# A change to a kernel

A Trainium2 kernel in raw Bass. Each change is traced through the code before it is run; then its result is given, and at the end why.

## The inputs

From the reference program:

~~~python
kernel_name = 'mk_adaln_ffn_d1_seqx_r2_9d275b'
~~~

The reference program's inputs, by name, type and shape:

~~~text
x: float32 [16, 512, 512]
fside_16xSxS_0: float32 [16, 512, 512]
cond_64: float32 [16, 64]
mask_BxS_bk0: bool [16, 512]
L0_cond_g_in: float32 [512]
L0_cond_null_attn_bias: float32 [16]
L0_cond_Wq: float32 [512, 1024]
L0_cond_Wkv: float32 [512, 128]
L0_cond_Wo: float32 [1024, 512]
L0_cond_g_out: float32 [512]
L0_ffn_norm_weight: float32 [512]
L0_ffn_router_weight: float32 [16, 512]
L0_ffn_router_bias: float32 [16]
L0_ffn_fc1_weight: float32 [16, 2048, 512]
L0_ffn_fc1_bias: float32 [16, 2048]
L0_ffn_fc2_weight: float32 [16, 512, 2048]
L0_ffn_fc2_bias: float32 [16, 512]
~~~

## The kernel

This version passes the check below. Parts that the changes do not touch are left out, as marked.

~~~python
from contextlib import ExitStack
import concourse.bass as bass
import concourse.mybir as mybir
from concourse.alu_op_type import AluOpType as ALU
F32 = mybir.dt.float32
F32R = mybir.dt.float32r
BF16 = mybir.dt.bfloat16
I32 = mybir.dt.int32
U32 = mybir.dt.uint32
U8 = mybir.dt.uint8
I16 = mybir.dt.int16
U16 = mybir.dt.uint16
ACT = mybir.ActivationFunctionType
AX_X = mybir.AxisListType.X
P = 128
B, S, D = 16, 512, 512
# ... lines 17 to 23 left out
CAP = N // E
# ... lines 25 to 70 left out
def make_lists(nc, ctx, io, keep):
    with ExitStack() as scope:
# ... lines 73 to 90 left out
        with nc.Block() as block:
            @block.sync
            def _(sp):
# ... lines 94 to 102 left out
            def _(pool):
# ... lines 104 to 126 left out
            def _(act):
# ... lines 128 to 142 left out
            def _(dve):
# ... lines 144 to 201 left out
def attend(nc, ctx, io, keep):
    with ExitStack() as scope:
# ... lines 204 to 243 left out
        bank = [scope.enter_context(nc.psum_tensor(f"attend_bank{n}", [P, 512], F32)) for n in range(8)]
# ... lines 245 to 320 left out
        with nc.Block() as block:
            @block.sync
            def _(sp):
# ... lines 324 to 414 left out
            def _(pool):
# ... lines 416 to 550 left out
            def _(act):
# ... lines 552 to 695 left out
            def _(dve):
# ... lines 697 to 923 left out
            def _(pe):
# ... lines 925 to 998 left out
                def keep_going(times, out):
                    for _ in range(times):
                        nc.tensor.transpose(out[:, 0:P], ident[:, :], ident[:, :])
                keep_going(55, bank[1])
                def turn(j, on, upto, edge):
# ... lines 1004 to 1035 left out
                    if on(0):
# ... lines 1037 to 1042 left out
                        if edge and j == 0:
                            keep_going(8, bank[1])
# ... lines 1045 to 1050 left out
                    if is_last(edge, on, -5):
                        keep_going(13, bank[0])
# ... lines 1053 to 1057 left out
                    if is_last(edge, on, -6):
                        keep_going(27, bank[0])
# ... lines 1060 to 1089 left out
                    if on(-6):
# ... lines 1091 to 1094 left out
                        if is_last(edge, on, -6):
                            keep_going(18, bank[0])
# ... lines 1097 to 1150 left out
        with nc.Block() as block:
            @block.sync
            def _(sp):
# ... lines 1154 to 1156 left out
            def _(pool):
# ... lines 1158 to 1160 left out
            def _(act):
# ... lines 1162 to 1164 left out
            def _(dve):
# ... lines 1166 to 1168 left out
            def _(pe):
                for s in cleared[4::5]:
                    pe.sem_clear(s)
def route_and_experts(nc, ctx, io, keep):
    HALF = CAP // 2
# ... lines 1174 to 1189 left out
    with ExitStack() as scope:
# ... lines 1191 to 1200 left out
        w1_lo = sb("w1_lo", [P, 2, 7, 2 * P], F32R)
# ... lines 1202 to 1207 left out
        p1_copy = sb("p1_copy", [P, HALF])
        p5_copy = sb("p5_copy", [P, HALF])
        u2_copy = sb("u2_copy", [P, HALF])
        x_hi = sb("x_hi", [P, 2, 7, 2, HALF], F32R)
        x_lo = sb("x_lo", [P, 2, 7, 2, HALF], F32R)
        x_raw = sb("x_raw", [P, 4, 2, HALF])
# ... lines 1214 to 1245 left out
        b_turn = bank("b_turn")
# ... lines 1247 to 1272 left out
        same_i, same, before = p1_copy[:, 0:P].bitcast(I32), p1_copy[:, P:2 * P], p5_copy[:, 0:P]
# ... lines 1274 to 1278 left out
        b_b11, b_b21, b_b12, b_b22 = b_y[0], b_y[1], b_b, b_turn
# ... lines 1280 to 1295 left out
        first_raw_ready, first_hi, first_lo, weight_step = sem("first_raw_ready"), sem("first_hi"), sem("first_lo"), sem("weight_step")
# ... lines 1297 to 1322 left out
        x_turned, x_raw_ready, t_ready = sem("x_turned"), sem("x_raw_ready"), sem("t_ready")
# ... lines 1324 to 1327 left out
        with nc.Block(no_gpsimd_drain=True) as block:
            @block.sync
            def _(sp):
# ... lines 1331 to 1378 left out
            def _(pool):
                def weight_sums(turn, g, slot):
                    pool.wait_ge(w1_in[slot], (turn + 1) * 16)
                    if not (isinstance(g, int) and g < 2):
                        pool.wait_ge(w1_lo_done, (g - 1) * 2)
                    alone(pool, passed)
                    a21, a11, a12, a22 = [w1_raw[:, slot, n, :] for n in range(4)]
                    s1, s2, s3, s4 = [s_raw[:, slot, n, :] for n in range(4)]
                    nc.gpsimd.tensor_tensor(s1, a21, a22, ALU.add).then_inc(s_done, 1)
                    nc.gpsimd.tensor_tensor(s3, a11, a21, ALU.subtract).then_inc(s_done, 1)
                    pool.wait_ge(s_done, g * 4 + 1)
                    nc.gpsimd.tensor_tensor(s2, s1, a11, ALU.subtract).then_inc(s_done, 1)
                    pool.wait_ge(s_done, g * 4 + 3)
                    nc.gpsimd.tensor_tensor(s4, a12, s2, ALU.subtract).then_inc(s_done, 1)
                def move_list(n):
                    pool.wait_ge(meta_in, n * CT * 16)
                    alone(pool, passed)
                    pool.wait_ge(list_ready, 2 * n)
                    alone(pool, passed)
                    pool.dma_start(ahead[:, :, :].rearrange("p f c -> p (f c)"),
                                   list_i[:, :, :, :].rearrange("a q f c -> a (q f c)").bitcast(U32)).then_inc(list_moved, 16)
                def fetch_meta(n):
                    if isinstance(n, int) and n == 0:
                        pool.wait_ge(meta_out, 16 * L)
                        pool.wait_ge(first_ids_ready, 2)
                    else:
                        pool.wait_ge(list_moved, n * 16)
                        alone(pool, passed)
                        pool.wait_ge(next_ready, 2 * n)
                    alone(pool, passed)
                    for c in range(CT):
                        pool.indirect_dma_start(rows_meta[:, c, :], None, keep["meta_dram"],
                                                bass.IndirectOffsetOnAxis(ahead[:, TOKEN, c:c + 1], 0)).then_inc(meta_in, 16)
                def fetch_rows(n):
                    first = isinstance(n, int) and n == 0
                    if first:
                        pool.wait_ge(first_ids_ready, 1)
                    else:
                        pool.wait_ge(list_moved, n * 16)
                        alone(pool, passed)
                        pool.wait_ge(x_turned, n * KD)
                    alone(pool, passed)
                    for c in range(CT):
                        pool.indirect_dma_start(rows[:, c, :], None, keep["xn_dram"],
                                                bass.IndirectOffsetOnAxis(ahead[:, SOURCE, c:c + 1], 0))\
                            .then_inc(first_rows[c] if first else rows_in, 16)
                def keep_ids(n):
                    nc.gpsimd.tensor_copy(next_ids[:, :], ahead[:, TOKEN, :]).then_inc(next_ready, 1)
                def adopt(n):
                    pool.wait_ge(next_ready, 2 * (n + 1))
                    alone(pool, passed)
                    nc.gpsimd.tensor_copy(ids[:, :], next_ids[:, :]).then_inc(ids_ready, 1)
                    nc.gpsimd.tensor_copy(weight[:, :], next_weight[:, :]).then_inc(weight_ready, 1)
                    pool.wait_ge(weight_ready, n + 1)
                    pool.wait_ge(ids_ready, n + 1)
                    alone(pool, passed)
                def add_rows(n):
                    for c in range(CT):
                        pool.wait_ge(y_scaled, n * CT + c + 1)
                        alone(pool, passed)
                        pool.indirect_dma_start(io["out"], bass.IndirectOffsetOnAxis(ids[:, c:c + 1], 0), y[:, c, :],
                                                None, compute_op=ALU.add).then_inc(y_added, 16)
                pool.iota(same_i, [[1, P]], base=P, channel_multiplier=-1).then_inc(same_int, 1)
                pool.memset(zero, 0.0).then_inc(iota_ready, 1)
                pool.memset(share[:, :], -(CAP + 1.0) / L).then_inc(iota_ready, 1)
                pool.iota(tile_id[:, :], [[1, J], [J, L]], base=0, channel_multiplier=0,
                          allow_small_or_imprecise_dtypes=True).then_inc(iota_ready, 1)
                pool.iota(part_id[:, :], [[1, 1]], base=0, channel_multiplier=1,
                          allow_small_or_imprecise_dtypes=True).then_inc(iota_ready, 1)
                pool.iota(ids_a[:, :], [[1, LA]], base=0, channel_multiplier=0,
                          allow_small_or_imprecise_dtypes=True).then_inc(iota_ready, 1)
                pool.iota(ids_b[:, :], [[2, LB]], base=1 - LB, channel_multiplier=0,
                          allow_small_or_imprecise_dtypes=True).then_inc(iota_ready, 1)
                pool.memset(pos_a[:, E:EP, :], -1.0).then_inc(iota_ready, 1)
                pool.memset(pos_b[:, E:EP, :], 0.0).then_inc(iota_ready, 1)
                pool.wait_ge(same_ready, 1)
                pool.affine_select(out=before, in_=same, compare_op=ALU.is_gt, fill=0.0, base=0,
                                   pattern=[[1, P]], channel_multiplier=-1).then_inc(before_ready, 1)
                pool.memset(spread_to[:, :, :], 1.0).then_inc(spread_ready, 1)
                pool.wait_ge(spread_ready, 1)
                pool.affine_select(out=spread_to[:, :, :], in_=spread_to[:, :, :], compare_op=ALU.is_equal, fill=0.0, base=0,
                                   pattern=[[-1, LB // CT], [1, P]], channel_multiplier=-(LB // CT)).then_inc(spread_ready, 1)
                pool.wait_ge(key_ready, 2)
# ... lines 1462 to 1468 stand in the diff
                weight_sums(1, 3, 1)
                pool.wait_ge(x_copied, 16)
                weight_sums(2, 4, 0)
                move_list(1)
                def of_expert(e):
                    first = isinstance(e, int)
                    fetch_rows(e + 1)
                    if first:
                        weight_sums(2, 5, 1)
                        fetch_meta(1)
                        adopt(0)
                    keep_ids(e + 1)
                    for q in range(4 if first else 3, Q + 2):
                        weight_sums(e * (Q // 2) + (q + 2) // 2, e * Q + (q + 2), q % 2)
                        if q == 7:
                            move_list(e + 2)
                        elif q == 8:
                            fetch_meta(e + 2)
                    add_rows(e)
                    weight_sums(e * (Q // 2) + (Q + 4) // 2, e * Q + (Q + 4), 0)
                    pool.wait_ge(y_added, (e + 1) * CT * 16)
                    adopt(e + 1)
                of_expert(0)
                with pool.Fori(1, E - 1) as e:
                    of_expert(e)
                for q in range(3, Q - 2):
                    weight_sums((E - 1) * (Q // 2) + (q + 2) // 2, (E - 1) * Q + q + 2, q % 2)
                add_rows(E - 1)
                pool.wait_ge(y_added, E * CT * 16)
                pool.wait_ge(meta_in, (E + 1) * CT * 16)
            @block.scalar
            def _(act):
                def split_w1_raw(turn, slot):
                    act.wait_ge(w1_in[slot], (turn + 1) * 16)
                    nc.scalar.activation(w1_hi[:, slot, 0:3, :], w1_raw[:, slot, 1:4, :], ACT.Copy).then_inc(w1_hi_done, 1)
                def split_w1_sums(g, slot):
                    act.wait_ge(s_done, (g + 1) * 4)
                    nc.scalar.activation(w1_hi[:, slot, 3:7, :], s_raw[:, slot, :, :], ACT.Copy)\
                        .then_inc(w1_hi_done, 1)
                def x_copy(n, k, source):
                    first = RAW_B12 if k < 2 else RAW_B22
                    act.wait_ge(x_turned, n * KD + k + 1)
                    nc.scalar.activation(x_raw[:, first:first + 2, k % 2, :],
                                         source[:, :].rearrange("p (b t) -> p b t", t=HALF), ACT.Copy)\
                        .then_inc(x_raw_ready, 1)
                def split_x_raw(n, side):
                    act.wait_ge(x_raw_ready, n * KD)
                    alone(act, passed)
                    nc.scalar.activation(side_of(x_hi, side, slice(B11, T1)),
                                         x_raw[:, RAW_B11:, :, :].rearrange("p b k t -> p (b k t)"), ACT.Copy)\
                        .then_inc(x_hi_ready, 1)
                def split_x_sums(n, side):
                    act.wait_ge(t_ready, (n + 1) * 8)
                    alone(act, passed)
                    nc.scalar.activation(side_of(x_hi, side, slice(T1, T4 + 1)),
                                         y[:, :, :].rearrange("p b n -> p (b n)"), ACT.Copy).then_inc(x_hi_ready, 1)
                def scale_row(n, c):
                    act.wait_ge(weight_ready, n + 1)
                    act.wait_ge(y_based, CT + n * CT + c + 1)
                    nc.scalar.activation(y[:, c, :], y[:, c, :], ACT.Copy, scale=weight[:, c:c + 1]).then_inc(y_scaled, 1)
                def last_bias(c):
                    act.wait_ge(weight_ready, E)
                    act.wait_ge(b2_in, E * 16)
                    nc.scalar.activation(y[:, c, :], b2[:, :], ACT.Copy, scale=weight[:, c:c + 1]).then_inc(bias_weighed, 1)
                def adopt_b1(e):
                    nc.scalar.activation(b1_now[:, :], b1[:, bass.ds(e, 1), :].rearrange("p o f -> p (o f)"), ACT.Copy)\
                        .then_inc(b1_ready, 1)
                def first_split(out, source):
                    nc.scalar.activation(side_of(x_hi, 0, slice(out, out + 1)), source, ACT.Copy).then_inc(first_hi, 1)
                def first_sum_split(out, ready):
                    act.wait_ge(t_ready, ready)
                    first_split(out, y[:, out - T1, :])
                def first_raw(out, source):
                    nc.scalar.activation(x_raw[:, out, :, :].rearrange("p k t -> p (k t)"), source, ACT.Copy)\
                        .then_inc(first_raw_ready, 1)
                def period(e, q, g, turn, ahead=True, begin=(), middle=(), end=()):
                    slot = q % 2
                    act.wait_ge(product_done, g * 7 + 1)
                    nc.scalar.activation(p1_copy[:, :], b_a[:, 0:HALF], ACT.Copy).then_inc(copy_done, 1)
                    for extra in begin:
                        extra()
                    act.wait_ge(product_done, 3 if isinstance(g, int) and g == 0 else g * 7 + 2)
                    nc.scalar.activation(p5_copy[:, :], b_b[:, 0:HALF], ACT.Copy).then_inc(copy_done, 1)
# ... lines 1552 to 1555 left out
                    nc.scalar.activation(u2_copy[:, :], b_a[:, 0:HALF], ACT.Copy).then_inc(copy_done, 1)
# ... lines 1557 to 1570 left out
                    nc.scalar.activation(h[:, 1, HALF:CAP], h[:, 1, HALF:CAP], ACT.Gelu,
                                         bias=b1_now[:, 2 * q + 1:2 * q + 2]).then_inc(gelu_done, 1)
                    act.wait_ge(product_done, g * 7 + 7)
                    nc.scalar.activation(h[:, 1, 0:HALF], b_a[:, 0:HALF], ACT.Gelu,
# ... lines 1575 to 1622 left out
                with act.Fori(0, E - 1) as e:
                    side = act.snap((e + 1) % 2)
                    for q in range(1, Q):
                        middle, end = (), ()
                        if q == 4:
                            middle = (lambda: x_copy(e + 1, 0, b_c),)
                            end = (lambda: x_copy(e + 1, 1, b_turn),)
                        elif q == 5:
                            middle = (lambda: x_copy(e + 1, 2, b_c),)
                            end = (lambda: x_copy(e + 1, 3, b_turn),)
# ... lines 1633 to 1645 left out
            def _(dve):
                def split_w1(g, slot, part):
                    dve.wait_ge(w1_hi_done, g * 2 + part + 1)
                    of, source = ((slice(0, 3), w1_raw[:, slot, 1:4, :]), (slice(3, 7), s_raw[:, slot, :, :]))[part]
                    nc.vector.tensor_tensor(w1_lo[:, slot, of, :], source, f32(w1_hi[:, slot, of, :]), ALU.subtract)\
                        .then_inc(w1_lo_done, 1)
                def digit(of, n, tiles, times):
                    return of[:, bass.ds(n, 1), tiles].rearrange("p o t -> p t o")\
                        .to_broadcast([P, tiles.stop - tiles.start, times])
# ... lines 1655 to 1699 left out
                def name_first():
                    dve.wait_ge(list_summed, 1)
                    nc.vector.tensor_copy(first_x[:, :, :].rearrange("a f b -> a (f b)"), b_turn[0:LA, 0:2 * LB]).then_inc(first_read, 1)
# ... lines 1703 to 1711 left out
                def name(n):
                    dve.wait_ge(list_summed, n + 1)
                    nc.vector.tensor_copy(name_odd[:, :], b_turn[LA:2 * LA, 2 * LB:4 * LB]).then_inc(name_ready, 1)
                    dve.wait_ge(name_ready, 3 * n - 2)
                    nc.vector.tensor_tensor(name_f[:, :], b_turn[0:LA, 0:2 * LB], name_odd[:, :], ALU.add).then_inc(name_ready, 1)
# ... lines 1717 to 1734 left out
                def x_sum(out, k, left, right):
                    nc.vector.tensor_tensor(y[:, out - T1, k * HALF:(k + 1) * HALF], left, right, ALU.subtract)\
                        .then_inc(t_ready, 1)
                def sum_at(n, k):
                    return y[:, n - T1, k * HALF:(k + 1) * HALF]
                def first_sum(out, left, right):
                    nc.vector.tensor_tensor(y[:, out - T1, :], left, right, ALU.subtract).then_inc(t_ready, 2)
                def first_low(out, source, ready):
                    dve.wait_ge(first_hi, ready)
                    nc.vector.tensor_tensor(side_of(x_lo, 0, slice(out, out + 1)), source,
                                            f32(side_of(x_hi, 0, slice(out, out + 1))), ALU.subtract).then_inc(first_lo, 1)
                def x_first(n, k, source):
                    dve.wait_ge(x_raw_ready, (n - 1) * KD + k + 1)
                    x_sum(T1, k, source[:, 0:HALF], x_raw[:, RAW_B11, k, :])
                def x_others(n, k, source):
                    dve.wait_ge(x_raw_ready, (n - 1) * KD + k + 3)
                    x_sum(T3, k, source[:, 0:HALF], x_raw[:, RAW_B12, k, :])
                    dve.wait_ge(t_ready, n * 8 + k + 1)
                    x_sum(T2, k, source[:, 0:HALF], sum_at(T1, k))
                    dve.wait_ge(t_ready, n * 8 + 4 + 3 * k)
                    x_sum(T4, k, source[:, HALF:CAP], sum_at(T2, k))
# ... lines 1756 to 1772 left out
                def period(q, g, ahead=True, middle=(), end=()):
# ... lines 1774 to 1779 left out
                    nc.vector.tensor_tensor(h[:, 0, 0:HALF], p1_copy[:, :], b_c[:, 0:HALF], ALU.add)\
# ... lines 1781 to 1786 left out
                    nc.vector.tensor_tensor(h[:, 0, HALF:CAP], u2_copy[:, :], b_b[:, 0:HALF], ALU.add)\
                        .then_inc(sum_done, 1)
                    dve.wait_ge(product_done, g * 7 + 6)
                    nc.vector.tensor_tensor(h[:, 1, HALF:CAP], p5_copy[:, :], b_a[:, 0:HALF], ALU.add)\
# ... lines 1791 to 1950 left out
                dve.wait_ge(first_raw_ready, 1)
                first_low(B11, raw_b11, 1)
                first_low(B21, b_b21[:, :], 2)
                dve.wait_ge(first_raw_ready, 2)
                first_sum(T1, raw_b12, raw_b11)
                dve.wait_ge(first_raw_ready, 3)
                dve.wait_ge(t_ready, 2)
# ... lines 1958 to 1960 left out
                dve.wait_ge(t_ready, 4)
# ... lines 1962 to 1969 left out
                def of_expert(e, side):
                    first = isinstance(e, int)
                    for q in range(1, Q):
# ... lines 1973 to 1987 left out
                        elif q == 4:
                            middle = (lambda: x_first(e + 1, 0, b_c),)
                            end = (lambda: x_first(e + 1, 1, b_turn),)
                            if first:
                                end += (lambda: hot(e + 2, 2), lambda: hot(e + 2, 3))
                        elif q == 5:
                            middle = (lambda: x_others(e + 1, 0, b_c),)
                            end = (lambda: x_others(e + 1, 1, b_turn),)
# ... lines 1996 to 2013 left out
            def _(pe):
                def make_list(n):
                    first = isinstance(n, int) and n == 0
                    if not first:
                        pe.wait_ge(hot_ready, 4 + n)
                        for t in range(0, NT, 2):
                            last = nc.tensor.matmul(b_turn[0:2 * LA, 0:4 * LB], hot_a[:, t:t + 2, :].rearrange("p t a -> p (t a)"),
                                                    named[:, t:t + 2, :, :].rearrange("p t f b -> p (t f b)"),
                                                    start=(t == 0), stop=(t == NT - 2))
                    for t in range(NT if first else 0):
                        if first and t % (NT // 2) == 0:
                            half = t // (NT // 2) + 1
                            if half == 2:
                                keep_going(6, b_c)
                            pe.wait_ge(hot_ready, 2 * half)
                            pe.wait_ge(first_part, half)
                        last = nc.tensor.matmul(b_turn[0:LA, 0:2 * LB], hot_a[:, t, :],
# ... lines 2031 to 2037 left out
                        last = nc.tensor.transpose(target[:, i * P:(i + 1) * P], rows[:, c, k * P:(k + 1) * P],
                                                   keep["ident"][:, :])
                    last.then_inc(x_turned, 1)
                def product(target, slot, w, side, x, first, last_in):
                    for k in range(2):
                        cols = slice(k * P, (k + 1) * P)
                        left_hi, left_lo = w1_hi[:, slot, w, cols], w1_lo[:, slot, w, cols]
                        right_hi = x_hi[:, bass.ds(side, 1), x, k, :].rearrange("p o t -> p (o t)")
                        right_lo = x_lo[:, bass.ds(side, 1), x, k, :].rearrange("p o t -> p (o t)")
                        for i, (left, right) in enumerate(((left_hi, right_hi), (left_hi, right_lo), (left_lo, right_hi))):
                            last = nc.tensor.matmul(target[:, 0:HALF], left, right, start=first and k == 0 and i == 0,
                                                    stop=last_in and k == 1 and i == 2, skip_group_check=True)
                    last.then_inc(product_done, 1)
                def fc2(e, q, f, c):
                    slot = q % 2
                    if f == 0 and q == 0:
                        pe.wait_ge(y_based, e * CT + c + 1)
                    cols = slice(c * P, (c + 1) * P)
                    last = matmul3(nc, b_y[c][:, :], (h_hi[:, slot, f, cols], h_lo[:, slot, f, cols]),
                                   (w2_hi[:, slot, f * D:(f + 1) * D], w2_lo[:, slot, f * D:(f + 1) * D]),
                                   q == 0 and f == 0, q == Q - 1 and f == 1)
                    if f == 1 and c == CT - 1:
                        last.then_inc(fc2_done, 1)
                    elif f == 1 and q == Q - 1:
                        last.then_inc(y_ready, 1)
                def fc2_first(e, q, g):
                    pe.wait_ge(w2_lo_done, g + 1)
                    pe.wait_ge(h_lo_done, g * 2 + 1)
                    fc2(e, q, 0, 0)
                    pe.wait_ge(h_lo_done, g * 2 + 2)
                    fc2(e, q, 1, 0)
                def period(e, q, g, side, rows=None, after_c0=None, after_p4=None, turned=None):
                    slot = q % 2
                    if rows is not None:
                        pe.wait_ge(gelu_done, g * 3)
                    if q == 0:
                        pe.wait_ge(x_lo_ready, (e - 1) * 2 + 1)
                    pe.wait_ge(w1_lo_done, g * 2 + 1)
                    product(b_a, slot, A11, side, B11, True, False)
                    if q == 0:
                        pe.wait_ge(x_lo_ready, (e - 1) * 2 + 2)
                    pe.wait_ge(w1_lo_done, g * 2 + 2)
                    product(b_b, slot, S1, side, T1, True, False)
                    if turned is not None:
                        turned()
                    product(b_c, slot, A12, side, B21, True, True)
                    if rows is not None:
                        fc2_first(rows[0], rows[1], g - 1)
                    pe.wait_ge(copy_done, g * 3 + 1)
                    product(b_a, slot, S2, side, T2, False, False)
                    if rows is not None:
                        fc2(*rows, 0, 1)
                    if after_c0 is not None:
                        after_c0()
                    pe.wait_ge(copy_done, g * 3 + 2)
                    product(b_b, slot, S4, side, B22, False, True)
                    pe.wait_ge(copy_done, g * 3 + 3)
                    product(b_a, slot, S3, side, T3, False, False)
                    if rows is not None:
                        fc2(*rows, 1, 1)
                        fc2(*rows, 0, 2)
                    pe.wait_ge(sum_done, g * 3 + 3)
                    product(b_a, slot, A22, side, T4, False, True)
                    if after_p4 is not None:
                        after_p4()
                    if rows is not None:
                        fc2(*rows, 1, 2)
                        fc2(*rows, 0, 3)
                        fc2(*rows, 1, 3)
                def turn_next(n, k, g):
                    if k % 2 == 0:
                        pe.wait_ge(sum_done, g * 3 + 1)
                    elif k == 1:
                        pe.wait_ge(list_ready, 2 * n)
                    else:
                        pe.wait_ge(t_ready, n * 8 + 2)
                    turn(n, k, b_c if k % 2 == 0 else b_turn)
                def list_after(n):
                    pe.wait_ge(t_ready, n * 8)
                    make_list(n)
# ... lines 2118 to 2123 stand in the diff
                        pe.wait_ge(lg_ready, j // 4 + 1)
                    last = nc.tensor.transpose(b_val[j // 4][:, (j % 4) * P:(j % 4 + 1) * P],
                                               lg[:, j * P:(j + 1) * P], keep["ident"][:, :])
                    if j % 4 == 3:
                        last.then_inc(val_turned, 1)
                pe.wait_ge(same_ready, 3)
                keep_going(16, b_turn)
                for n in range(ROUNDS):
                    pe.wait_ge(counted_a, 2 * (n + 1))
                    nc.tensor.matmul(b_met[:, 0:4], same_h, count_a[:, :], start=True, stop=False)
                    pe.wait_ge(counted_d, 2 * (n + 1))
                    nc.tensor.matmul(b_met[:, 0:4], same_r, count_d[:, :], start=False, stop=True).then_inc(summed, 1)
                    if n < ROUNDS - 1:
                        keep_going(11, b_turn)
                pe.wait_ge(before_ready, 1)
                pe.wait_ge(iota_ready, 8)
                nc.tensor.matmul(b_gt[:, 0:1], same, share[:, :], start=True, stop=False)
                nc.tensor.matmul(b_eq[:, 0:1], same, share[:, :], start=True, stop=False)
                keep_going(12, b_turn)
                pe.wait_ge(gt_ranked, 1)
                nc.tensor.matmul(b_gt[:, 0:1], before, rank_g[:, W - 1:W], start=False, stop=True).then_inc(gt_summed, 1)
                nc.tensor.matmul(b_eq[:, 0:1], same, rank_g[:, W - 1:W], start=False, stop=False)
                keep_going(8, b_turn)
                pe.wait_ge(eq_ranked, 1)
                nc.tensor.matmul(b_eq[:, 0:1], before, rank_e[:, W - 1:W], start=False, stop=True).then_inc(eq_summed, 1)
                keep_going(2, b_turn)
                pe.wait_ge(flag_ready, 1)
                for j in range(J):
                    nc.tensor.matmul(b_pos[j // 4][:, (j % 4) * P:(j % 4 + 1) * P], flag_g[:, j * P:(j + 1) * P],
                                     ident_r, start=j % 4 == 0, stop=False, skip_group_check=True)
                keep_going(3, b_turn)
                for j in range(J):
                    if j % 4 == 0:
                        pe.wait_ge(flag_ready, j // 4 + 2)
                    last = nc.tensor.matmul(b_pos[j // 4][:, (j % 4) * P:(j % 4 + 1) * P], flag_e[:, j * P:(j + 1) * P],
                                            ident_r, start=False, stop=j % 4 == 3, skip_group_check=True)
                    if j % 4 == 3:
                        last.then_inc(pos_turned, 1)
                pe.sem_inc(fc2_done, 1)
                keep_going(18, b_c)
                make_list(0)
                pe.wait_ge(spread_ready, 2)
                pe.wait_ge(first_read, 1)
                for n in range(LB // CT):
                    last = nc.tensor.matmul(b_spread[:, 0:2 * CT], spread_to[:, n, :], first_x[:, :, n * CT:(n + 1) * CT],
                                            start=n == 0, stop=n == LB // CT - 1)
                last.then_inc(first_spread, 1)
                keep_going(24, b_c)
                for c in range(CT):
                    if c > 0:
                        keep_going(3, b_c)
                    pe.wait_ge(first_rows[c], 16)
                    for k in range(KD):
                        target = ((b_b11, b_b21), (b_b12, b_b22))[c // 2][k // 2]
                        at = (k % 2) * HALF + (c % 2) * P
                        last = nc.tensor.transpose(target[:, at:at + P], rows[:, c, k * P:(k + 1) * P], keep["ident"][:, :])
                        if c % 2 == 1 and k % 2 == 1:
                            last.then_inc(x_turned, 1)
                pe.wait_ge(w1_lo_done, 1)
                pe.wait_ge(first_lo, 1)
# ... lines 2184 to 2192 stand in the diff
                pe.wait_ge(copy_done, 2)
                pe.wait_ge(first_lo, 5)
                product(b_b, 0, S4, 0, B22, False, True)
# ... lines 2196 to 2201 stand in the diff
                def of_expert(e, side, next_side):
                    first = isinstance(e, int)
                    for q in range(1, Q):
                        after_c0, after_p4, turned = None, None, None
                        if first and q == 2:
                            after_c0 = lambda: make_list(1)
                        elif q in (4, 5):
                            after_c0 = lambda: turn_next(e + 1, (q - 4) * 2, e * Q + q)
                            if q == 5:
                                turned = lambda: pe.wait_ge(t_ready, (e + 1) * 8 + 1)
                            after_p4 = lambda: turn_next(e + 1, (q - 4) * 2 + 1, e * Q + q)
                        elif q == 6:
                            after_c0 = lambda: list_after(e + 2)
                            turned = lambda: pe.wait_ge(t_ready, (e + 1) * 8 + 5)
                        period(e, q, e * Q + q, side, (e, q - 1), after_c0, after_p4, turned)
                    period(e + 1, 0, e * Q + Q, next_side, (e, Q - 1))
                of_expert(0, 0, 1)
                with pe.Fori(1, E - 1) as e:
                    of_expert(e, pe.snap(e % 2), pe.snap((e + 1) % 2))
                for q in range(1, Q):
                    period(E - 1, q, (E - 1) * Q + q, (E - 1) % 2, (E - 1, q - 1))
                fc2_first(E - 1, Q - 1, G - 1)
                for c in range(1, CT):
                    for f in range(2):
                        fc2(E - 1, Q - 1, f, c)
def program(nc, io):
    ctx = ExitStack()
    with ctx:
        def sb(name, shape, dt=F32):
            return ctx.enter_context(nc.sbuf_tensor(name, shape, dt))
        keep = {
            "ident": sb("ident", [P, P]),
            "logits": sb("logits", [P, NT + 1, E]),
            "unseen": sb("unseen_tiles", [P, NT]),
            "xn_filled": ctx.enter_context(nc.semaphore("xn_filled")),
            "xn_dram": nc.dram_tensor("xn_dram", [(NT + 1) * P, D], F32).ap(),
            "meta_dram": nc.dram_tensor("meta_dram", [N, E], F32).ap(),
            "weight_dram": nc.dram_tensor("weight_dram", [4 * KO, P], F32).ap(),
            "kl_dram": nc.dram_tensor("kl_dram", [NPAIR, KCOLS], I32).ap(),
        }
        with ExitStack() as scope:
            def sa(name, shape, dt=F32):
                return scope.enter_context(nc.sbuf_tensor(name, shape, dt))
            keep |= {
                "half": sa("half", [P, 1]),
                "causal": sa("causal", [P, 2, P]),
                "hidden": sa("hidden", [P, NT + 1, P], BF16),
                "has_key": sa("has_key", [P, NT]),
                "kl": sa("kl_row", [1, NPAIR * KCOLS], I32),
                "wq_hi": sa("wq_hi", [P, KD, H * DH], F32R), "wq_lo": sa("wq_lo", [P, KD, H * DH], F32R),
                "wkv_hi": sa("wkv_hi", [P, KD, 3 * DH], F32R), "wkv_lo": sa("wkv_lo", [P, KD, 3 * DH], F32R),
                "wo_hi": sa("wo_hi", [P, KO, D], F32R), "wo_lo": sa("wo_lo", [P, KO, D], F32R),
                "null_k": sa("null_k_row", [P, DH]), "null_bias": sa("null_bias_row", [P, H]),
                "g_out": sa("g_out_row", [P, D]), "norm_w": sa("norm_w_row", [P, D]),
                "router_b": sa("router_b_row", [P, E]), "router_wT": sa("router_wT_sb", [P, KD, E]),
                "kl_i": sa("kl_i", [P, 2, KCOLS], I32), "kl_f": sa("kl_f", [P, 2, KCOLS]),
                "hit": sa("hit", [P, 2]), "g_col": sa("g_col", [P, KD]),
                "bias": sa("bias", [P, H, P]), "sc": sa("sc", [P, H, P]), "spread_w": sa("spread_w", [P, 2, KO, P]),
                "rows": sa("rows_y_xn", [P, 2, D]),
                "hi_done": scope.enter_context(nc.semaphore("hi_done")),
                "lo_done": scope.enter_context(nc.semaphore("lo_done")),
                "lists_done": scope.enter_context(nc.semaphore("lists_done")),
                "const_in": scope.enter_context(nc.semaphore("const_in")),
                "consts_ready": scope.enter_context(nc.semaphore("consts_ready")),
                "setup_step": scope.enter_context(nc.semaphore("setup_step")),
                "raw_in": [scope.enter_context(nc.semaphore(n)) for n in ("wkv_in", "wq_in")],
            }
            weights = keep["rows"][:, :, :].rearrange("p a d -> p (a d)")
            keep["wkv_raw"] = weights[:, 0:KD * 3 * DH].rearrange("p (k n) -> p k n", k=KD)
            keep["wq_raw"] = [keep[name][:, :, :].rearrange("p h j -> p (h j)").rearrange("p (k n) -> p k n", k=KD // 2)
                              for name in ("bias", "sc")]
            lists = keep["spread_w"][:, :, :, :].rearrange("p w g q -> p (w g q)").rearrange("p (n k) -> p n k", k=NT * QT)
            keep |= {name: lists[:, n, :] for n, name in enumerate(
                ("rank_k", "pairs", "key_tile", "bias_tile", "off_diag", "query_tile", "carry", "junk"))}
            keep["signals"] = {}
            for at, (name, n) in enumerate(ATTEND_SIGNALS.items()):
                holder = scope if at < CLEARED else ctx
                keep["signals"][name] = [holder.enter_context(nc.semaphore(f"attend_{name}{k}")) for k in range(n)]
            make_lists(nc, ctx, io, keep)
            attend(nc, ctx, io, keep)
        route_and_experts(nc, ctx, io, keep)
def kernel(x, fside_16xSxS_0, cond_64, mask_BxS_bk0, L0_cond_g_in, L0_cond_null_attn_bias, L0_cond_Wq,
           L0_cond_Wkv, L0_cond_Wo, L0_cond_g_out, L0_ffn_norm_weight, L0_ffn_router_weight,
# ... lines 2285 to 2322 left out
~~~

## The check

Each version is built for the chip and then run in the instruction-level simulator with its race detector on. The run must end, and the outputs must be finite and agree with the reference within bounds. A version can fail by a data race, a semaphore race, a deadlock, NaN or inf, wrong values, a read of memory that it has not written, or a refusal by the build. The simulator fills memory that was never written with NaN and refuses most reads of bytes that still belong to an earlier tile.

## Change 1, to the kernel above

~~~diff
--- before.py
+++ after.py
@@ -1462,7 +1462,7 @@
                 weight_sums(0, 0, 0)
                 weight_sums(0, 1, 1)
                 fetch_rows(0)
-                pool.wait_ge(t_ready, 8)
+                pool.wait_ge(first_lo, 7)
                 weight_sums(1, 2, 0)
                 fetch_meta(0)
                 keep_ids(0)
@@ -2118,6 +2118,9 @@
                 def keep_going(times, out):
                     for _ in range(times):
                         nc.tensor.matmul(out[:, 0:3 * P], same_r, whole, start=True, stop=True)
+                def stay_warm(times):
+                    for _ in range(times):
+                        nc.tensor.matmul(b_turn[:, 0:HALF], w1_lo[:, 0, 0, 0:P], w1_lo[:, 0, 0, :], start=True, stop=True)
                 whole = h_lo[:, 0, 0, 0:3 * P]
                 for j in range(J):
                     if j % 4 == 0:
@@ -2184,9 +2187,13 @@
                 product(b_a, 0, A11, 0, B11, True, False)
                 pe.wait_ge(first_lo, 2)
                 product(b_c, 0, A12, 0, B21, True, True)
+                pe.wait_ge(first_raw_ready, 3)
+                stay_warm(8)
                 pe.wait_ge(w1_lo_done, 2)
                 pe.wait_ge(first_lo, 3)
                 product(b_b, 0, S1, 0, T1, True, False)
+                pe.wait_ge(first_hi, 5)
+                stay_warm(5)
                 pe.wait_ge(copy_done, 1)
                 pe.wait_ge(first_lo, 4)
                 product(b_a, 0, S2, 0, T2, False, False)
@@ -2196,6 +2203,7 @@
                 pe.wait_ge(copy_done, 3)
                 pe.wait_ge(first_lo, 6)
                 product(b_a, 0, S3, 0, T3, False, False)
+                stay_warm(4)
                 pe.wait_ge(sum_done, 3)
                 pe.wait_ge(first_lo, 7)
                 product(b_a, 0, A22, 0, T4, False, True)
~~~

### Trace

1. The hunks in order.
   - Pool: the wait before `weight_sums(1, 2, 0)` changes from `t_ready` 8 to `first_lo` 7.
   - PE: new helper `stay_warm`, a closed F32R matmul into `b_turn[:, 0:HALF]` reading `w1_lo[:, 0, 0, ...]`.
   - PE after the A12 product: wait `first_raw_ready` 3, then eight `stay_warm`.
   - PE after the S1 product: wait `first_hi` 5, then five.
   - PE after the S3 product: four more, with no new wait.

2. Pool gate: is anything ordered by `t_ready` 8 lost? The first round makes T1 to T4, each `first_sum` adding 2, so 8 means all four sums are written. `first_lo` counts seven low parts, the seventh wanted by `product(b_a, 0, A22, 0, T4, False, True)`. Its low part is source minus high part: the T4 sum on DVE, `first_sum_split` on ACT behind `t_ready`, then `first_low` behind `first_hi`. Reaching 7 therefore implies all the sums, and the new gate is later than the old.

3. Can Pool then wait for ever? Before the gate it has issued `weight_sums(0, 0, 0)`, `weight_sums(0, 1, 1)` and `fetch_rows(0)`, which supply the first weights and rows. The seventh low part would have to need `s_done` beyond 8, `meta_in` or `next_ready`. PE needs `first_lo`, `w1_lo_done` up to 2, `copy_done` and `sum_done` for turn 0, and with this change also `first_raw_ready` 3 and `first_hi` 5. The middle of the DVE start-up is left out, but no printed line links a low part to group 2 or the metadata.

4. Helper shapes: four `c` tiles of 128 in `CAP` give `CAP` = 512 and `HALF` = 256. Stationary is [128,128], moving [128,256], output [128,256] fp32, 1 KiB in one bank. Both operands are F32R in SBUF at the same partitions, and TensorE writes PSUM. Legal.

5. Who writes `w1_lo[:, 0, 0, :]`? `split_w1` part 0 fills entries 0:3 and raises `w1_lo_done`; `pe.wait_ge(w1_lo_done, 1)` stands before the first product. All 256 columns are written by then.

6. Could group 2 overwrite slot 0 under the last four matmuls? Part 0 writes entries 0:3 together. Entry 2 is A22, read by the seventh product, after `stay_warm(4)`. A rewrite safe for that product follows its completion, and the Trainium skill's TensorE page says matmuls start and end in program order. The warmers are covered with it.

7. Is `b_turn` free at `stay_warm(8)`? It is `b_b22`, filled by the transposes with `c` = 2, 3 and `k` = 2, 3. Its earlier list reading was closed by `pe.wait_ge(first_read, 1)`. What reads it afterwards? ACT's `first_raw` copies blocks to `x_raw`. DVE uses `raw_b11` after count 1 and `raw_b12` after count 2, and waits for 3 before the later sums; B21 is read straight from `b_b21`. The third copy is thus most plausibly B22, and PE waits for exactly it. Completion of that ACT instruction orders its read.

8. Might another reader remain, such as the high split of B22 or a T2/T3 sum taking `b_b22` directly? Those calls are in left-out lines. The DVE wait for the third copy points to `raw_b22` as source for the sums; the ACT source is not shown. This remains unresolved, with no printed line showing a direct read.

9. Is `first_hi` 5 reachable at its new place? By product order the fifth split is B22. PE has finished products 1 to 3, so ACT can pass `product_done` 1 and 3, make copies 1 and 2, and run its `begin` extras. A cycle needs split 5 behind `product_done` 4, the S2 product. B22's split depends on no product, and low part 5 is wanted straight after S2; a later place is unlikely, though unseen.

10. Accumulation: `b_a` stays open across the later warmers, and `b_b` across the second and third groups. The PSUM page limits `start` clearing to the written 2 KiB bank, here `b_turn`, so those partial sums keep their bits. No product counter moves, since the warmers carry no increment.

11. Later use of `b_turn`: `make_list(1)` in q = 2 starts afresh at `t == 0` on the same engine, followed by `name` behind `list_summed`. The garbage is never read. The last four warmers find no new reader, since x turning for the next expert comes at q = 4.

12. Forecast: a pass is expected. The riskiest access is the first `stay_warm(8)` write over `b_b22`, closed by `pe.wait_ge(first_raw_ready, 3)`. If a hidden split reads that bank directly, a data race would come first; a cycle on `first_hi` 5 is less likely.

Verdict before the run: it passes the check (chance of passing: 74 in 100).

### Result

The version passed the check. It also gave the right result on a Trainium2 chip.

## Why change 1 passed

A near version failed with a data race:

~~~text
RaceCondition: Single-core race (core 0)
WRITE(experts_h_lo) without proper synchronization with prior op READ(experts_h_lo) which is PE instruction #2933, but this WRITE is only synchronized with PE instructions through #2922.
Prior Instruction I-10746 :  PE Matmult out=[dt.float32@experts_b_turn_set:[[512, 128], [1, 384]]] in=[dt.float32r@experts_h_lo_set:[[2048, 128], [1, 384]], dt.float32r@experts_h_lo_set:[[2048, 128], [1, 128]]] start_tensor_calc=True stop_tensor_calc=True tile_size=(128, 128) tile_position=(0, 0) 
[cut]
~~~

From that version to this one:

~~~diff
--- before.py
+++ after.py
@@ -2119,4 +2119,7 @@
                     for _ in range(times):
                         nc.tensor.matmul(out[:, 0:3 * P], same_r, whole, start=True, stop=True)
+                def stay_warm(times):
+                    for _ in range(times):
+                        nc.tensor.matmul(b_turn[:, 0:HALF], w1_lo[:, 0, 0, 0:P], w1_lo[:, 0, 0, :], start=True, stop=True)
                 whole = h_lo[:, 0, 0, 0:3 * P]
                 for j in range(J):
@@ -2186,10 +2189,10 @@
                 product(b_c, 0, A12, 0, B21, True, True)
                 pe.wait_ge(first_raw_ready, 3)
-                keep_going(7, b_turn)
+                stay_warm(8)
                 pe.wait_ge(w1_lo_done, 2)
                 pe.wait_ge(first_lo, 3)
                 product(b_b, 0, S1, 0, T1, True, False)
                 pe.wait_ge(first_hi, 5)
-                keep_going(4, b_turn)
+                stay_warm(5)
                 pe.wait_ge(copy_done, 1)
                 pe.wait_ge(first_lo, 4)
@@ -2201,9 +2204,8 @@
                 pe.wait_ge(first_lo, 6)
                 product(b_a, 0, S3, 0, T3, False, False)
-                keep_going(2, b_turn)
+                stay_warm(4)
                 pe.wait_ge(sum_done, 3)
                 pe.wait_ge(first_lo, 7)
                 product(b_a, 0, A22, 0, T4, False, True)
-                keep_going(3, b_turn)
                 def of_expert(e, side, next_side):
                     first = isinstance(e, int)
~~~

The easiest break is a filler matmul's read against the next writer of its operand. In the near version, `keep_going` reads `whole = h_lo[:, 0, 0, 0:3 * P]`. The message reports a write of `experts_h_lo` ordered with PE only through #2922, while the read is #2933. The blamed read is likely in `keep_going(3, b_turn)` after the A22 product: counting matmuls alone, 2 fillers, 6 product matmuls and 3 fillers make 11, the printed gap. The message does not name the call, and the writer is left out.

Here `stay_warm` reads `w1_lo[:, 0, 0, :]`, and no filler follows A22. `pe.wait_ge(w1_lo_done, 1)` puts the low split before the first read. `split_w1` rewrites entries 0:3 in one instruction, and A22, entry 2, is still read by `product(b_a, 0, A22, 0, T4, False, True)`. So a rewrite ordered after that product is ordered after every filler, since the TensorE page gives matmuls program-order completion. The full chain to that rewrite is not printed.

The output bank, `b_turn` alias `b_b22`, is guarded by `pe.wait_ge(first_raw_ready, 3)`, a line also in the near version. The older `keep_going` calls read `h_lo` before these expert products, so later product completions can cover them.

The trace in hindsight. Step 6 decided it: the fillers precede the seventh product, which reads the same `w1_lo` split output. Step 10 is false in "`b_b` across the second and third groups": S1 opens `b_b` and `product(b_b, 0, S4, 0, B22, False, True)` closes it before S3, so it is open only across the second group, and `b_a` across all three. Step 7's identity of the third copy, step 8's hidden readers and step 9's fifth split rested on left-out lines. The pass shows no reported race on `b_turn` and no hang on `first_hi` 5 in the simulator. The separate chip run gave the right result. The trace did not compare the choice of `w1_lo` with the `h_lo` operand of `keep_going`.

To carry over. When adding PE filler matmuls, check the next writer of the operand they read: that writer's wait should cover the filler, for example through a real product that comes after it and reads the same unit of rewriting, as the TensorE page's program-order completion then covers the filler too.
